# A change to a kernel

A Trainium2 kernel in raw Bass. Each change is traced through the code before it is run; then its result is given, and at the end why.

## The inputs

From the reference program:

~~~python
kernel_name = 'mk_flamingo_gated_d1_seqx_r8_3669c9'
~~~

The reference program's inputs, by name, type and shape:

~~~text
x: float32 [32, 128, 128]
ctx_1024: float32 [32, 120, 128]
mask_SxS2_ik0: int32 [128, 120]
g_xattn: float32 [1]
g_ffn: float32 [1]
L0_xattn_Wq: float32 [128, 128]
L0_xattn_bq: float32 [128]
L0_xattn_Wk: float32 [128, 128]
L0_xattn_bk: float32 [128]
L0_xattn_Wv: float32 [128, 128]
L0_xattn_bv: float32 [128]
L0_xattn_Wo: float32 [128, 128]
L0_xattn_bo: float32 [128]
L0_ffn_gate_w: float32 [128, 8]
L0_ffn_gate_b: float32 [8]
L0_ffn_w1: float32 [8, 128, 512]
L0_ffn_b1: float32 [8, 512]
L0_ffn_w2: float32 [8, 512, 128]
L0_ffn_b2: float32 [8, 128]
~~~

## The kernel

This version passes the check below. Parts that the changes do not touch are left out, as marked.

~~~python
from contextlib import ExitStack
import concourse.bass as bass
from concourse import mybir
F32 = mybir.dt.float32
F32R = mybir.dt.float32r
I32 = mybir.dt.int32
U32 = mybir.dt.uint32
ALU = mybir.AluOpType
ACT = mybir.ActivationFunctionType
AX_X = mybir.AxisListType.X
B, LQ, D = 32, 128, 128
LK = 120
NH, DK = 16, 8
NE, FF = 8, 512
NC = FF // 128
GB = 4
NG = B // GB
HG = 4
NHG = NH // HG
NP = GB * NHG
TOK = GB * LQ
# ... lines 22 to 30 left out
SB = (6, 2)
NB = len(SB)
SB0 = [sum(SB[:b]) for b in range(NB)]
LAST = [SB0[b] + SB[b] for b in range(NB)]
TS = 256
TH = TS // 128
NTB = [(2 * n * TOK + NE * (TS - 1)) // TS for n in SB]
N0 = [sum(NTB[:b]) for b in range(NB + 1)]
NTM = max(NTB)
CAP = [n * TOK for n in SB]
NJ = max(CAP) // TS
ROWS = [NE * c + NE * TS for c in CAP]
W_B1 = FF + NC * D
W_B2 = W_B1 + NC
WROW = W_B2 + D
NW = 4
NZ = 6
# ... lines 48 to 57 stand in the diff
SUBS = [2 * TH * (n + 1) for n in NTB]
CA = NC // TH
PAIRS = 4
DRAIN_PAIRS = {32: 4, 33: 4, 34: 4, 35: 4, 36: 4, 37: 4}
NEVER = 10 ** 6
def round_plan():
    subs, pre, k = {}, {}, 0
    for b in range(NB):
        j, k = 0, max(k, GB * (LAST[b] + 1) + 5)
        if k < NR:
            pre[k - 1] = b
        while j < SUBS[b] and k < NR:
            n = 2 * DRAIN_PAIRS.get(k, PAIRS)
            subs[k] = [(b, i) for i in range(j, min(j + n, SUBS[b]))]
            j, k = j + n, k + 1
    return subs, pre
PLAN, PRE = round_plan()
ROUND_OF = {key: k for k, keys in PLAN.items() for key in keys}
PLANNED = [sum(1 for key in ROUND_OF if key[0] == b) for b in range(NB)]
FIRST_SUB = min(PLAN, default=B)
LAST_U = min(NHG * (FIRST_SUB - 1) + 1, NHG * B - 1)
STEPS = [(b, i) for b in range(NB) for i in [o[0] for o in OPENING] + list(range(SUBS[b] // 2))]
# ... lines 80 to 85 left out
def rows_out(i):
    return i - TH if i >= TH else None
ZT_THROUGH = [sum(1 for key in STEPS[:m + 1] if rows_in(*key)) for m in range(len(STEPS))]
YO_THROUGH = [sum(1 for key in STEPS[:m + 1] if rows_out(key[1]) is not None) for m in range(len(STEPS))]
STEP_OF_ROWS = {(b, q): m for m, (b, i) in enumerate(STEPS) for q in rows_in(b, i)}
def step_round(b, i):
    if i < 0:
        return min([k for k, c in PRE.items() if c == b], default=NEVER)
    return ROUND_OF.get((b, 2 * i + 1), NEVER)
LATE_STEP = min(m for m, key in enumerate(STEPS) if step_round(*key) >= LATE)
LATE_U = min(TH * N0[b] + i for b in range(NB) for i in range(TH * NTB[b]) if ROUND_OF.get((b, 2 * i), NEVER) >= LATE)
# ... lines 97 to 102 left out
def tile_of(n):
    b = max(b for b in range(NB) if N0[b] <= n)
    return b, n - N0[b]
def rows_of(q):
    b, i = tile_of(q // TH)
    return b, TH * i + q % TH
def in_u(n):
# ... lines 110 to 116 stand in the diff
    G, p = divmod(k, GB)
    found = []
    for one in EXTRAS[p]:
        F = G + one[1] if one else -1
        if one and (0 < F if one[0] in FIRST else 0 <= F) and F < NG:
# ... lines 122 to 133 left out
def wait(eng, sem, value):
    if value > 0:
        eng.wait_ge(sem, value)
def build(nc, x, ctx, mask, g_x, g_f, wq, bq, wk, bk, wv, bv, wo, bo, gate_w, gate_b, w1, b1, w2, b2,
          ident, sel, iota, hmask, out):
    with ExitStack() as es:
        def sb(name, shape, dt=F32):
            return es.enter_context(nc.sbuf_tensor(name, shape, dt))
        def ps(name):
# ... lines 143 to 150 stand in the diff
        ctx_sb = sb("ctx_sb", [LK, B, D])
        I = sb("I", [128, 128])
        I_r = sb("I_r", [128, 128], F32R)
# ... lines 154 to 159 stand in the diff
        one_f = sb("one_f", [128, 128])
        jt = sb("jt", [128, NJ])
        ones = sb("ones", [128, 128], F32R)
        ebase = sb("ebase", [128, NB, NE])
# ... lines 164 to 167 left out
        mask_i = sb("mask_i", [128, LK], I32)
# ... lines 169 to 179 left out
        wv_sb = sb("wv_sb", [128, D])
        bv_sb = sb("bv_sb", [128, 1])
        bvb = sb("bvb", [128, 128])
        wo_sb = sb("wo_sb", [128, D])
        bo_sb = sb("bo_sb", [128, D])
# ... lines 185 to 187 left out
        b2t = sb("b2t", [NE, D])
# ... lines 189 to 192 left out
        rstd1 = sb("rstd1", [128, 2, GB])
        stat2 = sb("stat2", [128, GB, 6])
# ... lines 195 to 201 stand in the diff
        Kb = sb("Kb", [128, 2, HG, KEYS])
        Kt = sb("Kt", [128, KEYS])
# ... lines 204 to 206 left out
        P = sb("P", [128, 4, HG, LK])
        PT = sb("PT", [LK, NPT, HG * LQ])
        orec = sb("orec", [128, LQ])
        OT = sb("OT", [128, TOK])
        xb = sb("xb", [128, GB, D])
# ... lines 212 to 215 left out
        idx = sb("idx", [128, GB, 8], U32)
        idxf = sb("idxf", [128, GB, 2])
# ... lines 218 to 221 left out
        pw = sb("pw", [128, NG, 2, GB])
        hot = sb("hot", [128, NG, 2, GB, NE])
        Mh = sb("Mh", [128, GB, NE], F32R)
        CU = sb("CU", [128, B + NB, NE], F32R)
# ... lines 226 to 237 stand in the diff
        tend = sb("tend", [128, NE, NE])
# ... lines 239 to 255 stand in the diff
        Eb = ps("E")
        Ob = ps("O")
# ... lines 258 to 265 left out
        zs_clear = [sem(f"zs_clear{b}") for b in range(NB)]
        out_done = sem("out_done")
        prep_dve = sem("prep_dve")
        prep_pool = sem("prep_pool")
# ... lines 270 to 289 left out
        rstd2_done = sem("rstd2_done")
        z2_done = sem("z2_done")
# ... lines 292 to 295 left out
        table_step = sem("table_step")
        tot_read = sem("tot_read")
        scat = [sem(f"scat{r}") for r in range(2)]
        w_in = [sem(f"w_in{r}") for r in range(NW)]
        z_in = [sem(f"z_in{r}") for r in range(NZ)]
        zt_done = sem("zt_done")
        u_ready = sem("u_ready")
# ... lines 303 to 309 stand in the diff
        N_FIRST = 16 * 8
        N_CONST = 16 * 10
        N_WPK = 16 * (NE + 3)
        X_PARTS = ((GB, 2 * GB), (2 * GB, B))
        C_PARTS = ((0, GB), (GB, 2 * GB), (2 * GB, B))
        def group_x(G):
            return X[:, G * GB:(G + 1) * GB, :]
        def batch_x(G, i):
            return X[:, G * GB + i, :]
        def bank(*key):
            return Sb[ENTRY[key]] if ENTRY[key] < NHG else Eb
        def ready(eng, *key):
            eng.wait_ge(e_ready, ENTRY[key] + 1)
        def freed(eng, *key):
            eng.wait_ge(e_free, ENTRY[key] + 1)
        def copied(eng, n):
            if n >= 0 and n % NHG:
                eng.wait_ge(pt_act, (NHG - 1) * (n // NHG) + n % NHG)
            elif n >= 0:
                eng.wait_ge(pt_dve, n // NHG + 1)
        def t_bank(n):
            return Ub if in_u(n) else Tb
        def u_bank(a):
# ... lines 333 to 342 stand in the diff
            sp.dma_start(I[:], ident).then_inc(in_first, 16)
            for dst, src in ((wk_sb[:], wk[:, :, 0:32]), (bk_raw[:], bk), (wq_sb[:], wq[:, :, 0:32]), (bq_raw[:], bq),
                             (hm[:], hmask), (wv_sb[:], wv)):
                sp.dma_start(dst, src).then_inc(in_first, 16)
            b0, b1_ = C_PARTS[0]
            sp.dma_start(ctx_sb[:, b0:b1_, :], ctx[b0:b1_].rearrange("b k d -> k b d")).then_inc(in_ctx[0], 16)
            sp.dma_start(mask_i[:], mask).then_inc(in_const, 16)
            for dst, src in ((gx, g_x), (gf, g_f), (bo_sb, bo), (bg_sb, gate_b), (iota_sb, iota)):
                sp.dma_start(dst[:], src.partition_broadcast(128)).then_inc(in_const, 16)
            for dst, src in ((wo_sb[:], wo), (bv_sb[:], bv), (wg_sb[:], gate_w), (b2_sb[:], b2)):
                sp.dma_start(dst, src).then_inc(in_const, 16)
            for r, (b0, b1_) in enumerate(X_PARTS):
# ... lines 355 to 364 stand in the diff
                        sp.dma_start(wpk[e, :, FF:W_B1].rearrange("p (c d) -> p c d", c=NC),
                                     w2[e].rearrange("(c p) d -> p c d", p=128)).then_inc(wpk_done, 16)
                    sp.dma_start(wpk[:, :, W_B1:W_B2].rearrange("e p c -> p e c"),
                                 b1.rearrange("p (e c) -> p e c", e=NE)).then_inc(wpk_done, 16)
                    sp.wait_ge(b2t_done, 1)
                    sp.dma_start(b2d, b2t[:]).then_inc(b2d_done, 16)
                    sp.wait_ge(b2d_done, 16)
                    sp.dma_start(wpk[:, :, W_B2:WROW].rearrange("e p d -> p e d"),
                                 b2d.partition_broadcast(128)).then_inc(wpk_done, 16)
# ... lines 374 to 380 stand in the diff
            def load_z(n):
                b, i = tile_of(n)
                if i == 0:
                    for q in range(2):
                        sp.wait_ge(scat[q], 16 * 2 * GB * ((LAST[b] + 1 - q) // 2))
                if n >= NZ:
                    c, j = tile_of(n - NZ)
                    sp.wait_ge(zt_done, ZT_THROUGH[STEP_OF_ROWS[c, TH * j + TH - 1]])
# ... lines 389 to 420 stand in the diff
            def entry(*key):
                if ENTRY[key] >= len(FIRST):
                    pe.wait_ge(e_free, ENTRY[key])
                return bank(*key)
            def z_entry(G):
                a = entry("Z", G)
                pe.wait_ge(z1_done, G + 1)
                for i in range(GB):
                    last = nc.tensor.transpose(a[:, i * LQ:(i + 1) * LQ], z1[:, i, :], I[:])
                last.then_inc(e_ready, 1)
            def c_entry(G):
                a = entry("C", G)
                pe.wait_ge(in_ctx[min(G, 2)], 16)
                for i in range(GB):
                    last = nc.tensor.transpose(a[:, i * LK:(i + 1) * LK], ctx_sb[:, G * GB + i, :], I[0:LK, 0:LK])
                last.then_inc(e_ready, 1)
# ... lines 437 to 444 left out
            def v_entry(G):
                a = entry("V", G)
                freed(pe, "C", G)
                for i in range(GB):
                    last = mm(a[0:LK, i * D:(i + 1) * D], cT[:, i * LK:(i + 1) * LK], wv_sb[:], start=True, stop=True)
                last.then_inc(e_ready, 1)
# ... lines 451 to 467 left out
            def transposes(n):
                pe.wait_ge(s_free, n + 1)
                copied(pe, prior_t(n))
                for j in range(HG):
                    last = nc.tensor.transpose(t_bank(n)[0:LK, j * LQ:(j + 1) * LQ], P[:, n % 4, j, :], I[:])
                last.then_inc(t_ready, 1)
            begun = {"batches": 0, "step": None}
            def steps_read():
                if begun["step"] is not None:
                    wait(pe, yo_done, YO_THROUGH[begun["step"]])
                    wait(pe, zt_done, ZT_THROUGH[begun["step"]])
            def values(k):
# ... lines 480 to 486 left out
                for g in range(NHG):
                    for j in range(HG):
                        mm(Ob[32 * j:32 * j + 32, 0:LQ], Vm[:, G % 2, i * HG + j, 32 * g:32 * g + 32],
                           PT[:, (NHG * k + g) % NPT, j * LQ:(j + 1) * LQ],
                           start=(g == 0), stop=(g == NHG - 1), tile_position=(0, 32 * j))
            def sums(k):
                steps_read()
                begun["batches"] = k + 1
                for g in range(NHG):
                    for j in range(HG):
                        last = mm(Ob[32 * j:32 * j + 32, LQ:2 * LQ], oneV[:, g, :],
                                  PT[:, (NHG * k + g) % NPT, j * LQ:(j + 1) * LQ],
                                  start=(g == 0), stop=(g == NHG - 1), tile_position=(0, 32 * j))
                last.then_inc(pv_done, 1)
            def proj_entry(G):
                a = entry("PROJ", G)
                pe.wait_ge(o_free, at(G, GB, GB) + 1)
                for i in range(GB):
                    last = mm(a[:, i * D:(i + 1) * D], OT[:, i * LQ:(i + 1) * LQ], wo_sb[:], start=True, stop=True)
                last.then_inc(e_ready, 1)
            def z2_entry(F):
# ... lines 508 to 514 stand in the diff
                freed(pe, "Z2", F)
                for i in range(GB):
                    last = mm(a[:, i * NE:(i + 1) * NE], z2T[:, i * LQ:(i + 1) * LQ], wg_sb[:], start=True, stop=True)
                last.then_inc(e_ready, 1)
            def rank_entry(F):
                a, c0 = entry("RANK", F), F * GB + sb_of(F)
                pe.wait_ge(route_step, at(F, ROUTE, R_COUNT))
                mm(a[:, 0:GB * NE], tri[:], Mh[:].rearrange("p i e -> p (i e)"), start=True, stop=False)
                last = mm(a[:, 0:GB * NE], ones[:], CU[:, c0:c0 + GB, :].rearrange("p i e -> p (i e)"), start=False,
                          stop=True)
                if F + 1 in LAST:
                    last = mm(a[:, GB * NE:(GB + 1) * NE], ones[:], CU[:, c0 + GB, :], start=True, stop=True)
                last.then_inc(e_ready, 1)
            entries = {"Z": z_entry, "C": c_entry, "K": k_entry, "Q": q_entry, "V": v_entry, "PROJ": proj_entry,
                       "Z2": z2_entry, "GATE": gate_entry, "RANK": rank_entry}
            def first_product(b, i):
                n, a = N0[b] + i // TH, TH * N0[b] + i
                pe.wait_ge(w_in[n % NW], 16 * (n // NW + 1))
                pe.wait_ge(zt_done, ZT_THROUGH[STEP_OF_ROWS[b, TH * (i // TH) + TH - 1]])
                before = prior(a, late_u)
                if before is not None:
# ... lines 536 to 540 left out
                for c in range(CA):
                    h = i % TH * CA + c
                    last = mm(u_bank(a)[:, c * TS:(c + 1) * TS], wbuf[:, n % NW, h * 128:(h + 1) * 128],
                              zT[:, n % 2, :], start=True, stop=True)
                last.then_inc(u_ready, 1)
            def y_step(b, i):
# ... lines 547 to 549 left out
                if before is not None:
                    wait(pe, yo_done, YO_THROUGH[before])
                    wait(pe, zt_done, ZT_THROUGH[before])
                if m == LATE_STEP:
                    pe.wait_ge(s_free, NHG * B)
# ... lines 555 to 557 left out
                q = rows_out(i)
                if q is not None:
                    n, h = N0[b] + q // TH, q % TH
                    pe.wait_ge(h_done, NC * (n + 1))
                    for c in range(NC):
                        last = mm(y[:, 2 * 128:3 * 128], H[:, n % 2, c, h * 128:(h + 1) * 128],
                                  wbuf[:, n % NW, FF + c * D:FF + (c + 1) * D], start=(c == 0), stop=(c == NC - 1))
                for q in rows_in(b, i):
# ... lines 566 to 572 stand in the diff
                    i, q = divmod(j, 2)
                    if q == 1:
                        y_step(b, i)
                    elif i < TH * NTB[b]:
                        first_product(b, i)
            def round_(k):
                ks = PLAN.get(k, [])
                old, new = 0 <= k - 1 < B, k + 1 < B
                first, middle, last = entries_of(k)
# ... lines 582 to 588 left out
                for g in range(NHG - 1):
# ... lines 590 to 592 left out
                    if k < B:
# ... lines 594 to 613 left out
            nc.tensor.transpose(Tb[0:NE, 0:D], b2_sb[:], I[:]).then_inc(b2p_ready, 1)
            pe.wait_ge(prep_dve, 13)
            mm(Ob[:, 0:D], bvb[:], wo_sb[:], start=True, stop=True).then_inc(bvo_ready, 1)
# ... lines 617 to 630 left out
        def _(act):
            def exps(n):
                act.wait_ge(max_done, n + 1)
                wait(act, t_ready, n - 3)
# ... lines 635 to 639 left out
            def copy_pt(n):
                act.wait_ge(t_ready, n + 1)
                wait(act, pv_done, n // NHG - 1)
                nc.scalar.copy(PT[:, n % NPT, :], t_bank(n)[0:LK, :]).then_inc(pt_act, 1)
            def evict(name, G):
# ... lines 645 to 652 left out
                elif name == "K":
                    ready(act, *key)
                    wait(act, kb_done, G)
# ... lines 656 to 662 left out
            def hidden(b, i):
                n, a = N0[b] + i // TH, TH * N0[b] + i
                act.wait_ge(u_ready, a + 1)
                if n >= 2:
                    c, j = tile_of(n - 2)
                    act.wait_ge(y_ready, STEP[c, TH * (j + 1) + TH - 1] + 1)
                for c in range(CA):
                    h = i % TH * CA + c
                    nc.scalar.activation(H[:, n % 2, h, :], u_bank(a)[:, c * TS:(c + 1) * TS], ACT.Relu,
                                         bias=wbuf[:, n % NW, W_B1 + h:W_B1 + h + 1]).then_inc(h_done, 1)
# ... lines 673 to 677 left out
            def round_(k):
                ks = PLAN.get(k, [])
                G, p = divmod(k, GB)
                first, _, last = entries_of(k)
# ... lines 682 to 712 left out
            nc.scalar.copy(b2t[:], Tb[0:NE, 0:D]).then_inc(b2t_done, 1)
# ... lines 714 to 719 left out
        def _(pool):
            def rstd(mv, r, done, G):
                nc.gpsimd.tensor_tensor(r[:, 0, :], mv[:, :, 1], eps4[:], ALU.add).then_inc(done, 1)
                pool.wait_ge(done, at(G, 2, 1))
                nc.gpsimd.tensor_tensor(r[:, 1, :], r[:, 0, :], mhalf4[:], ALU.pow).then_inc(done, 1)
            def normalise(dst, G, mv, r, done, r_done):
                pool.wait_ge(r_done, at(G, 2, 2))
                for i in range(GB):
                    ins = nc.gpsimd.tensor_scalar(dst[:, i, :], batch_x(G, i), mv[:, i, 0:1], r[:, 1, i:i + 1],
                                                  ALU.subtract, ALU.mult)
                ins.then_inc(done, 1)
            def masked_keys(G):
# ... lines 732 to 734 left out
                for j in range(HG):
                    ins = nc.gpsimd.tensor_scalar(Kb[:, G % 2, j, :], Kt[:], hm[:, j:j + 1], None, ALU.mult)
                ins.then_inc(kb_done, 1)
            def residual_base(G):
                if G >= 1:
                    freed(pool, "PROJ", G - 1)
                nc.gpsimd.tensor_tensor(xb[:], group_x(G), bo_sb[:].unsqueeze(1).broadcast_to((128, GB, D)),
                                        ALU.add).then_inc(xb_done, 1)
            def scatter(F, part, parts):
                if part == 0:
                    b = sb_of(F)
                    if F in SB0:
                        pool.wait_ge(zs_clear[b], 16)
                    pool.wait_ge(z2_done, F + 1)
                    pool.wait_ge(route_step, at(F, ROUTE, R_POS))
                for i in range(GB):
                    for k in range(2):
                        if (2 * i + k) * parts // (2 * GB) != part:
                            continue
# ... lines 754 to 771 stand in the diff
                if 0 <= G + F < NG and G + F + 1 not in LAST:
                    for part in parts:
                        scatter(G + F, part, GB)
                if p == 2 and 0 <= G - 1 < NG:
                    pool.wait_ge(ln2_step, at(G - 1, 2, 2))
# ... lines 777 to 783 stand in the diff
                if p == 2 and G + 1 < NG:
                    masked_keys(G + 1)
                if p == 3 and G + 2 < NG:
                    pool.wait_ge(ln1_step, at(G + 2, 2, 2))
                    rstd(mv1, rstd1, rstd1_done, G + 2)
                    ready(pool, "Z", G + 1)
# ... lines 790 to 799 stand in the diff
            nc.gpsimd.memset(oneV[:], 0.0).then_inc(const_done, 1)
            pool.wait_ge(const_done, 1)
            for g in range(NHG):
                nc.gpsimd.memset(oneV[:, g, DK * g:DK * g + DK], 1.0)
            nc.gpsimd.memset(Vm[:], 0.0).then_inc(const_done, 1)
            pool.wait_ge(const_done, 2)
            for G in range(2):
                pool.wait_ge(ln1_step, at(G, 2, 2))
                rstd(mv1, rstd1, rstd1_done, G)
                if G == 0:
                    normalise(z1, 0, mv1, rstd1, z1_done, rstd1_done)
                    masked_keys(0)
                else:
                    ready(pool, "Z", 0)
                    normalise(z1, 1, mv1, rstd1, z1_done, rstd1_done)
            pool.wait_ge(prep_dve, 16)
# ... lines 816 to 823 stand in the diff
            def apart():
                v.memset(spare[0:1, :], 0.0)
            def stats(stat, mv, G, step):
                for i in range(GB):
                    ins = v.bn_stats(stat[:, i, :], batch_x(G, i))
# ... lines 829 to 842 left out
            def row_max(n):
# ... lines 844 to 846 left out
                v.tensor_reduce(nmax[:, n % 4, :], Sb[n % NHG][:, 0:HG * LK].rearrange("p (j k) -> p j k", j=HG),
                                AX_X, ALU.max, negate=True).then_inc(max_done, 1)
            def copy_pt(n):
                dve.wait_ge(t_ready, n + 1)
                wait(dve, pv_done, n // NHG - 1)
                v.tensor_copy(PT[:, n % NPT, :], t_bank(n)[0:LK, :]).then_inc(pt_dve, 1)
            def unload(k):
                dve.wait_ge(pv_done, k + 1)
                G, i = divmod(k, GB)
                v.reciprocal(orec[:], Ob[:, LQ:2 * LQ]).then_inc(orec_done, 1)
# ... lines 857 to 859 left out
                v.tensor_tensor(OT[:, i * LQ:(i + 1) * LQ], Ob[:, 0:LQ], orec[:], ALU.mult).then_inc(o_free, 1)
            def residual(G):
                ready(dve, "PROJ", G)
                dve.wait_ge(xb_done, G + 1)
                v.tensor_tensor(group_x(G), bank("PROJ", G)[:].rearrange("p (i d) -> p i d", i=GB), xb[:],
                                ALU.add).then_inc(e_free, 1)
            def route(F, part):
                count = [(0, 0, ROUTE_1, R_COUNT, R_COUNT, R_POS)[part]]
                def then(ins, needed=True):
                    count[0] += 1
                    ins.then_inc(route_step, 1)
                    if needed:
                        dve.wait_ge(route_step, at(F, ROUTE, count[0]))
                if part == 0:
                    ready(dve, "GATE", F)
                    v.tensor_tensor(gs[:], bank("GATE", F)[:, 0:GB * NE].rearrange("p (i e) -> p i e", i=GB),
                                    bg_sb[:].unsqueeze(1).broadcast_to((128, GB, NE)),
                                    ALU.add).then_inc(e_free, 1)
                elif part == 1:
# ... lines 879 to 889 left out
                    assert count[0] == ROUTE_1
                elif part == 2:
                    dve.wait_ge(route_step, at(F, ROUTE, ROUTE_1))
                    c0 = F * GB + sb_of(F)
                    for k in range(2):
                        ins = v.tensor_tensor(hot[:, F, k, :, :], iota_sb[:].unsqueeze(1).broadcast_to((128, GB, NE)),
                                              idxf[:, :, k].unsqueeze(2).broadcast_to((128, GB, NE)), ALU.is_equal)
                    then(ins)
                    then(v.tensor_tensor(Mh[:], hot[:, F, 0, :, :], hot[:, F, 1, :, :], ALU.add))
                    for i in range(GB):
                        then(v.tensor_tensor(CU[:, c0 + i + 1, :], CU[:, c0 + i, :].bitcast(F32),
                                             Mh[:, i, :].bitcast(F32), ALU.add))
                    assert count[0] == R_COUNT
                elif part == 3:
                    ready(dve, "RANK", F)
                    ins = v.tensor_tensor(pe8[:], bank("RANK", F)[:, 0:GB * NE].rearrange("p (i e) -> p i e", i=GB),
                                          ebase[:, sb_of(F), :].unsqueeze(1).broadcast_to((128, GB, NE)), ALU.add)
                    if F + 1 in LAST:
                        ins = v.tensor_copy(tot[:], bank("RANK", F)[:, GB * NE:(GB + 1) * NE])
                    ins.then_inc(e_free, 1)
                elif part == 4:
# ... lines 911 to 916 stand in the diff
                    dve.wait_ge(ediff_done, F + 1)
                    then(v.tensor_scalar(esum[:], ediff[:], 1.0, None, ALU.add))
                    then(v.reciprocal(prec[:], esum[:]))
                    then(v.tensor_scalar(pw[:, F, 0, :], prec[:], tf[:, 0:1], None, ALU.mult))
                    then(v.tensor_tensor(pw[:, F, 1, :], pw[:, F, 0, :], ediff[:], ALU.mult), False)
# ... lines 922 to 928 stand in the diff
                    if needed:
                        dve.wait_ge(table_step, NTAB * b + count[0])
                if part == 0:
                    freed(dve, "RANK", SB0[b] + BG - 1)
                    v.tensor_tensor(tcmp[:], jt[:].unsqueeze(1).broadcast_to((128, NE, NJ)),
                                    tot[:].unsqueeze(2).broadcast_to((128, NE, NJ)),
                                    ALU.is_lt).then_inc(tot_read, 1)
                    dve.wait_ge(tot_read, b + 1)
                    then(v.tensor_reduce(nt8[:], tcmp[:], AX_X, ALU.add))
                    then(v.tensor_tensor(tend[:], upto[:], nt8[:].unsqueeze(1).broadcast_to((128, NE, NE)), ALU.mult))
                    then(v.tensor_reduce(end8[:], tend[:], AX_X, ALU.add))
                    assert count[0] == 3
                elif part == 1:
                    then(v.tensor_tensor(icmp[:, 0:NT, :], end8[:].unsqueeze(1).broadcast_to((128, NT, NE)),
# ... lines 943 to 967 stand in the diff
                y = y_bank(m)
                dve.wait_ge(y_ready, m + 1)
# ... lines 970 to 975 stand in the diff
                    elif len(rows) == 2:
                        ins = v.tensor_copy(zT[:], y[:, 2 * 128:4 * 128].rearrange("p (h q) -> p h q", h=2))
                    else:
                        ins = v.tensor_copy(zT[:, n % 2, h * 128:(h + 1) * 128], y[:, 3 * 128:4 * 128])
                    ins.then_inc(zt_done, 1)
# ... lines 981 to 988 stand in the diff
                    i, q = divmod(j, 2)
                    if q == 1:
                        y_step(b, i)
# ... lines 992 to 1001 stand in the diff
                G, p = divmod(k, GB)
                first, middle, _ = entries_of(k)
                if k < B:
# ... lines 1005 to 1008 left out
                if 0 <= k - 1 < B:
                    unload(k - 1)
                step(ks[1:2])
                if k < B:
# ... lines 1013 to 1015 left out
                if p < 3 and 0 <= G - 2 < NG:
                    route(G - 2, {0: 2, 1: 4, 2: 5}[p])
                if p == 1 and G - 2 == NG - 1:
                    route(G - 2, 5)
                step(ks[3:4])
                if p == 1 and G - 1 in LAST:
                    table(sb_of(G - 2), 0)
                    if G >= NG:
                        table(sb_of(G - 2), 1)
                step(ks[5:6])
# ... lines 1026 to 1038 stand in the diff
                if p == 1 and 0 <= G - 1 < NG:
                    freed(dve, "PROJ", G - 1)
                    apart()
                    stats(stat2, mv2, G - 1, ln2_step)
                if p == 2 and G + 2 < NG:
# ... lines 1044 to 1046 left out
                if p == 3 and 0 <= G - 1 < NG:
# ... lines 1048 to 1057 left out
            isq = 1.0 / float(DK) ** 0.5
            stats(stat1, mv1, 0, ln1_step)
            made(v.tensor_scalar(wq_sb[:], wq_sb[:], isq, None, ALU.mult), False)
            for g in range(NHG):
                r = slice(32 * g, 32 * g + 32)
                v.tensor_scalar(bqn[r, :], bq_raw[r, g:g + 1], isq, None, ALU.mult)
                ins = v.tensor_copy(bkn[r, :], bk_raw[r, g:g + 1])
            made(ins)
            made(v.tensor_copy(I_r[:], I[:]), False)
            dve.wait_ge(in_const, N_CONST)
            made(v.tensor_scalar(mbias[:], mask_i[:], 0.0, MASKED, ALU.is_equal, ALU.mult))
            made(v.tensor_reduce(mtmp[:, 0:1], mbias[:], AX_X, ALU.max))
            made(v.tensor_scalar(mtmp[:, 1:2], mtmp[:, 0:1], 0.0, None, ALU.is_equal))
            made(v.reciprocal(mtmp[:, 2:3], mtmp[:, 1:2]))
            made(v.tensor_tensor(mtmp[:, 3:4], mtmp[:, 1:2], mtmp[:, 2:3], ALU.mult), False)
            made(v.tensor_copy(mb_r[:], mbias[:]), False)
# ... lines 1074 to 1081 stand in the diff
            made(v.tensor_scalar(tri[:], tri_i[:], 0.0, None, ALU.is_gt), False)
            for b in range(NB):
                v.tensor_scalar(ebase[:, b, :], it[:, 0:NE], float(CAP[b]), float(TS), ALU.mult, ALU.add)
            v.tensor_scalar(jt[:], it[:, 0:NJ], float(TS), None, ALU.mult)
            made(v.tensor_tensor(upto[:], it[:, 0:NE].unsqueeze(1).broadcast_to((128, NE, NE)),
                                 it[:, 0:NE].unsqueeze(2).broadcast_to((128, NE, NE)), ALU.is_le))
# ... lines 1088 to 1090 left out
            v.scalar_tensor_tensor(bo_sb[:], Ob[:, 0:D], mtmp[:, 3:4], bo_sb[:], ALU.mult, ALU.add).then_inc(o_free, 1)
# ... lines 1092 to 1096 left out
            for b in range(NB):
                if PLANNED[b] == 0:
                    for i, _ in OPENING:
# ... lines 1100 to 1109 stand in the diff
           L0_ffn_b1, L0_ffn_w2, L0_ffn_b2):
    import numpy as np
    import concourse.bacc as bacc
    from concourse.bass_utils import run_bass_kernel_spmd
    r = np.arange(128)
    rows = np.stack([(4 * (r // 8 % 4) + g) * DK + r % DK for g in range(NHG)])
    def stacked(w):
        return np.ascontiguousarray(np.transpose(np.asarray(w)[rows], (2, 0, 1)))
    def stacked_bias(b):
        return np.ascontiguousarray(np.asarray(b)[rows].T)
# ... lines 1120 to 1125 left out
    arrays = {
# ... lines 1127 to 1129 left out
        "wv": c(a(L0_xattn_Wv).T), "bv": c(a(L0_xattn_bv).reshape(D, 1)),
# ... lines 1131 to 1144 left out
    res = run_bass_kernel_spmd(nc, [named], core_ids=[0])
    return res.results[0]["out_0"]
~~~

## The check

Each version is built for the chip and then run in the instruction-level simulator with its race detector on. The run must end, and the outputs must be finite and agree with the reference within bounds. A version can fail by a data race, a semaphore race, a deadlock, NaN or inf, wrong values, a read of memory that it has not written, or a refusal by the build. The simulator fills memory that was never written with NaN and refuses most reads of bytes that still belong to an earlier tile.

## Change 1, to the kernel above

~~~diff
--- before.py
+++ after.py
@@ -48,10 +48,15 @@
 ROUTE_1, ROUTE = 4, 17
 R_COUNT = 10
 R_POS = 13
-NTAB, TAB_AT = 17, 11
-NYG = 16
+NTAB = 10
+ZW, Z_TOK, Z_EXP = D + 4, D, D + 1
+TRASH = 2
+NYO = 6
+UB = GB // 2
+NU = B // UB
+NYG = 4
 NPT = 8
-ZROW = 8 * D
+ZROW = 8 * ZW
 NIT = 48
 LEAD = TH + 1
 OPENING = ((-2, (0, 1)), (-1, (2,))) if TH == 2 else ((-1, (0, 1)),)
@@ -110,7 +115,8 @@
     return n % 2 == 1 and n <= LAST_U
 def prior_t(n):
     return max([m for m in range(max(n - 3, 0), n) if in_u(m) == in_u(n)], default=-1)
-NGATHER = 2 * B
+RESULTS_AT = 3
+COMBINE_FROM = 24
 def sb_of(F):
     return max(b for b in range(NB) if SB0[b] <= F)
 def entries_of(k):
@@ -143,8 +149,8 @@
             return es.enter_context(nc.psum_tensor(name, [128, 512], F32))
         def sem(name):
             return es.enter_context(nc.semaphore(name))
-        zs = [nc.dram_tensor(f"zs{b}", [ROWS[b], D], F32, kind="Internal").ap() for b in range(NB)]
-        ys = [nc.dram_tensor(f"ys{b}", [NTB[b] * TS, D], F32, kind="Internal").ap() for b in range(NB)]
+        zs = [nc.dram_tensor(f"zs{b}", [ROWS[b], ZW], F32, kind="Internal").ap() for b in range(NB)]
+        res = nc.dram_tensor("res", [TRASH + 2 * B * LQ, D], F32, kind="Internal").ap()
         wpk = nc.dram_tensor("wpk", [NE, 128, WROW], F32, kind="Internal").ap()
         b2d = nc.dram_tensor("b2d", [NE, D], F32, kind="Internal").ap()
         X = sb("X", [128, B, D])
@@ -154,6 +160,8 @@
         iota_sb = sb("iota_sb", [128, NE])
         it_i = sb("it_i", [128, NIT], I32)
         it = sb("it", [128, NIT])
+        tok_i = sb("tok_i", [128, B], I32)
+        tokf = sb("tokf", [128, B])
         tri_i = sb("tri_i", [128, 128], I32)
         tri = sb("tri", [128, 128], F32R)
         zero = sb("zero", [128, ZROW])
@@ -195,7 +203,7 @@
         mv2 = sb("mv2", [128, GB, 2])
         rstd2 = sb("rstd2", [128, 2, GB])
         z1 = sb("z1", [128, GB, D])
-        z2 = sb("z2", [128, 2, GB, D])
+        z2 = sb("z2", [128, 2, GB, ZW])
         z1T = sb("z1T", [128, TOK])
         cT = sb("cT", [128, KEYS])
         Q = sb("Q", [128, 2, TOK])
@@ -226,12 +234,6 @@
         pe8 = sb("pe8", [128, GB, NE])
         pm = sb("pm", [128, 2, GB, NE])
         posf = sb("posf", [128, NG, 2, GB])
-        st8 = sb("st8", [128, NE])
-        corr = sb("corr", [128, NE])
-        hcor = sb("hcor", [128, max(SB) * 2 * GB, NE])
-        ycor = sb("ycor", [128, max(SB) * 2 * GB])
-        ysum = sb("ysum", [128, max(SB) * 2 * GB])
-        ypos = sb("ypos", [128, NG, 2, GB], U32)
         posu = sb("posu", [128, NG, 2, GB], U32)
         tcmp = sb("tcmp", [128, NE, NJ])
         nt8 = sb("nt8", [128, NE])
@@ -239,17 +241,18 @@
         end8 = sb("end8", [128, NE])
         icmp = sb("icmp", [128, NTM, NE])
         imul = sb("imul", [128, NTM, NE])
-        exf = sb("exf", [128, NTM])
+        exf = sb("exf", [128, NB, NTM])
         stf = sb("stf", [128, NTM])
         rowa = sb("rowa", [128, NTM])
         rowt = sb("rowt", [128, NTM])
         tab = sb("tab", [128, NB, 2, NTM], I32)
         wbuf = sb("wbuf", [128, NW, WROW])
-        zin = sb("zin", [128, NZ, TH, D])
+        zin = sb("zin", [128, NZ, TH, ZW])
         zT = sb("zT", [128, 2, TS])
         H = sb("H", [128, 2, NC, TS])
-        yo = sb("yo", [128, 2, TH, D])
-        yg = sb("yg", [128, NYG, D])
+        yo = sb("yo", [128, NYO, TH, D])
+        dpos = sb("dpos", [128, NYO + 2, TH], U32)
+        yg = sb("yg", [128, NYG, UB, 2, D])
         spare = sb("spare", [128, 1])
         Sb = [ps(f"S{g}") for g in range(NHG)]
         Tb = ps("T")
@@ -303,7 +306,7 @@
         h_done = sem("h_done")
         y_ready = sem("y_ready")
         yo_done = sem("yo_done")
-        y_out = [sem(f"y_out{r}") for r in range(2)]
+        y_out = [sem(f"y_out{r}") for r in range(NYO)]
         yg_in = [sem(f"yg_in{r}") for r in range(NYG)]
         comb_done = sem("comb_done")
         block = es.enter_context(nc.Block())
@@ -333,10 +336,11 @@
             return Tb if late_u(a) else Ub
         def y_bank(m):
             return Sb[0] if late_step(m) else Ob
-        def stores_before(b, i, r):
-            return sum(1 for n in range(N0[b] + i) if n % 2 == r)
-        def gathers_before(b):
-            return 2 * GB * SB0[b]
+        def stored(eng, tiles):
+            for r in range(NYO):
+                wait(eng, y_out[r], 16 * TH * ((tiles - r + NYO - 1) // NYO))
+        def unit_x(u):
+            return X[:, u * UB:(u + 1) * UB, :]
         @block.sync
         def _(sp):
             sp.dma_start(X[:, 0:GB, :], x[0:GB].rearrange("b q d -> q b d")).then_inc(in_first, 16)
@@ -355,10 +359,10 @@
                 sp.dma_start(X[:, b0:b1_, :], x[b0:b1_].rearrange("b q d -> q b d")).then_inc(in_x[r], 16)
                 c0, c1 = C_PARTS[r + 1]
                 sp.dma_start(ctx_sb[:, c0:c1, :], ctx[c0:c1].rearrange("b k d -> k b d")).then_inc(in_ctx[r + 1], 16)
-            sp.wait_ge(prep_pool, 3)
+            sp.wait_ge(prep_pool, 4)
             for b in range(NB):
-                sp.dma_start(zs[b].rearrange("(p n r) d -> p n (r d)", p=128, r=ZROW // D),
-                             zero[:].unsqueeze(1).broadcast_to((128, ROWS[b] // 128 * D // ZROW, ZROW))).then_inc(zs_clear[b], 16)
+                sp.dma_start(zs[b].rearrange("(p n r) d -> p n (r d)", p=128, r=ZROW // ZW),
+                             zero[:].unsqueeze(1).broadcast_to((128, ROWS[b] // 128 * ZW // ZROW, ZROW))).then_inc(zs_clear[b], 16)
                 if b == 0:
                     sp.dma_start(wpk[:, :, 0:FF], w1).then_inc(wpk_done, 16)
                     for e in range(NE):
@@ -374,7 +378,7 @@
             def load_w(n):
                 b, i = tile_of(n)
                 if i == 0:
-                    sp.wait_ge(table_step, NTAB * b + TAB_AT)
+                    sp.wait_ge(table_step, NTAB * (b + 1))
                 wait(sp, yo_done, TH * (n - NW + 1))
                 e = sp.value_load(tab[0:1, b, 1, i:i + 1], min_val=0, max_val=NE - 1)
                 sp.dma_start(wbuf[:, n % NW, :], wpk[bass.ds(e, 1)].squeeze(0)).then_inc(w_in[n % NW], 16)
@@ -389,32 +393,46 @@
                 row = sp.value_load(tab[0:1, b, 0, i:i + 1], min_val=0, max_val=ROWS[b] - TS)
                 sp.dma_start(zin[:, n % NZ, :, :], zs[b][bass.ds(row, TS)].rearrange("(h p) d -> p h d", p=128)
                              ).then_inc(z_in[n % NZ], 16)
-            def store(b, i):
-                n = N0[b] + i
-                sp.wait_ge(yo_done, TH * (n + 1))
-                sp.dma_start(ys[b][i * TS:(i + 1) * TS].rearrange("(h p) d -> p h d", p=128),
-                             yo[:, n % 2, :, :]).then_inc(y_out[n % 2], 16)
-            def result(G):
-                sp.wait_ge(comb_done, 2 * GB * (G + 1))
-                sp.dma_start(out[G * GB:(G + 1) * GB].rearrange("b q d -> q b d"), group_x(G)).then_inc(out_done, 16)
+            def load_results(u):
+                if u >= NYG:
+                    sp.wait_ge(comb_done, 2 * UB * (u - NYG + 1))
+                r0 = TRASH + 2 * LQ * UB * u
+                sp.dma_start(yg[:, u % NYG, :, :, :].rearrange("p i k d -> p i (k d)"),
+                             res[r0:r0 + 2 * LQ * UB].rearrange("(i p k) d -> p i (k d)", p=LQ, k=2)
+                             ).then_inc(yg_in[u % NYG], 16)
+            def result(u):
+                sp.wait_ge(comb_done, 2 * UB * (u + 1))
+                sp.dma_start(out[u * UB:(u + 1) * UB].rearrange("b q d -> q b d"), unit_x(u)).then_inc(out_done, 16)
             sp.wait_ge(wpk_done, N_WPK)
-            w_next = z_next = 0
+            w_next = z_next = u_next = 0
             for b in range(NB):
-                for i in range(-1, NTB[b]):
-                    if i >= 0:
-                        store(b, i)
+                for i in range(NTB[b]):
                     known = N0[b + 1]
-                    if b + 1 < NB and ROUND_OF.get((b, 2 * TH * (i + 2) - 1), NEVER) > GB * (LAST[b + 1] + 1) + 1:
+                    if b + 1 < NB and ROUND_OF.get((b, 2 * TH * (i + 1) - 1), NEVER) > GB * (LAST[b + 1] + 1) + 1:
                         known = N0[b + 2]
-                    while w_next < min(N0[b] + i + 1 + NW, known):
+                    while w_next < min(N0[b] + i + NW, known):
                         load_w(w_next)
                         w_next += 1
-                    while z_next < min(N0[b] + i + 1 + NZ, known):
+                    while z_next < min(N0[b] + i + NZ, known):
                         load_z(z_next)
                         z_next += 1
-            for G in range(NG):
-                result(G)
-            sp.wait_ge(out_done, 16 * NG)
+                    if b and i >= RESULTS_AT:
+                        if u_next == 0:
+                            stored(sp, N0[b])
+                        while u_next < min(NYG + 2 * (i - RESULTS_AT), 2 * SB0[b]):
+                            load_results(u_next)
+                            u_next += 1
+            while u_next < 2 * SB0[-1]:
+                load_results(u_next)
+                u_next += 1
+            for u in range(u_next):
+                result(u)
+            stored(sp, N0[NB])
+            for u in range(u_next, NU):
+                load_results(u)
+            for u in range(u_next, NU):
+                result(u)
+            sp.wait_ge(out_done, 16 * NU)
         @block.tensor
         def _(pe):
             mm = nc.tensor.matmul
@@ -508,7 +526,7 @@
                 a = entry("Z2", F)
                 pe.wait_ge(z2_done, F + 1)
                 for i in range(GB):
-                    last = nc.tensor.transpose(a[:, i * LQ:(i + 1) * LQ], z2[:, F % 2, i, :], I[:])
+                    last = nc.tensor.transpose(a[:, i * LQ:(i + 1) * LQ], z2[:, F % 2, i, 0:D], I[:])
                 last.then_inc(e_ready, 1)
             def gate_entry(F):
                 a = entry("GATE", F)
@@ -566,7 +584,7 @@
                     n, h = N0[b] + q // TH, q % TH
                     c0 = 3 if i != OPENING[0][0] else 2 + (TH * N0[b] + q) % 2
                     pe.wait_ge(z_in[n % NZ], 16 * (n // NZ + 1))
-                    last = nc.tensor.transpose(y[:, c0 * 128:(c0 + 1) * 128], zin[:, n % NZ, h, :], I[:])
+                    last = nc.tensor.transpose(y[:, c0 * 128:(c0 + 1) * 128], zin[:, n % NZ, h, 0:D], I[:])
                 last.then_inc(y_ready, 1)
             def pair(keys):
                 for b, j in keys:
@@ -754,18 +772,15 @@
                         nc.gpsimd.indirect_dma_start(
                             out=zs[sb_of(F)], out_offset=bass.IndirectOffsetOnAxis(ap=posu[:, F, k, i:i + 1], axis=0),
                             in_=z2[:, F % 2, i, :], in_offset=None).then_inc(scat[F % 2], 16)
-            def gather(n):
-                i, k = divmod(n, 2)
-                b = sb_of(i // GB)
-                if n == 2 * GB * SB0[b]:
-                    pool.wait_ge(table_step, NTAB * (b + 1))
-                    for q in range(2):
-                        pool.wait_ge(y_out[q], 16 * stores_before(b, NTB[b], q))
-                wait(pool, comb_done, n - NYG + 1)
+            def scatter_out(b, i):
+                q = rows_out(i)
+                if q is None:
+                    return
+                n, h = N0[b] + q // TH, q % TH
+                pool.wait_ge(yo_done, TH * N0[b] + q + 1)
                 nc.gpsimd.indirect_dma_start(
-                    out=yg[:, n % NYG, :], out_offset=None, in_=ys[b],
-                    in_offset=bass.IndirectOffsetOnAxis(ap=ypos[:, i // GB, k, i % GB:i % GB + 1], axis=0),
-                ).then_inc(yg_in[n % NYG], 16)
+                    out=res, out_offset=bass.IndirectOffsetOnAxis(ap=dpos[:, n % (NYO + 2), h:h + 1], axis=0),
+                    in_=yo[:, n % NYO, h, :], in_offset=None).then_inc(y_out[n % NYO], 16)
             def round_(k):
                 G, p = divmod(k, GB)
                 F, parts = SCATTERS[p]
@@ -777,7 +792,7 @@
                     rstd(mv2, rstd2, rstd2_done, G - 1)
                     if G >= 3:
                         pool.wait_ge(scat[(G - 1) % 2], 16 * 2 * GB * ((G - 1) // 2))
-                    normalise(z2[:, (G - 1) % 2, :, :], G - 1, mv2, rstd2, z2_done, rstd2_done)
+                    normalise(z2[:, (G - 1) % 2, :, 0:D], G - 1, mv2, rstd2, z2_done, rstd2_done)
                 if G - 1 in LAST:
                     for part in LAST_SCATTERS[p] if G < NG else range(GB) if p == 1 else ():
                         scatter(G - 2, part, GB)
@@ -790,10 +805,14 @@
                     normalise(z1, G + 2, mv1, rstd1, z1_done, rstd1_done)
                 if p == 3 and G < NG:
                     residual_base(G)
+                for b, j in PLAN.get(k, []):
+                    if j % 2:
+                        scatter_out(b, j // 2)
             nc.gpsimd.memset(eps4[:], EPS)
             nc.gpsimd.memset(mhalf4[:], -0.5)
             nc.gpsimd.iota(it_i[:], pattern=[[1, NIT]], base=0, channel_multiplier=0).then_inc(prep_pool, 1)
             nc.gpsimd.iota(tri_i[:], pattern=[[1, 128]], base=0, channel_multiplier=-1).then_inc(prep_pool, 1)
+            nc.gpsimd.iota(tok_i[:], pattern=[[2 * LQ, B]], base=TRASH, channel_multiplier=2).then_inc(prep_pool, 1)
             nc.gpsimd.memset(zero[:], 0.0).then_inc(prep_pool, 1)
             for b in range(NB):
                 nc.gpsimd.memset(CU[:, SB0[b] * GB + b, :].bitcast(F32), 0.0)
@@ -816,8 +835,10 @@
             pool.wait_ge(o_free, 1)
             for k in range(NR):
                 round_(k)
-            for n in range(NGATHER):
-                gather(n)
+            for b in range(NB):
+                for j in range(PLANNED[b], SUBS[b]):
+                    if j % 2:
+                        scatter_out(b, j // 2)
         @block.vector
         def _(dve):
             v = nc.vector
@@ -911,6 +932,9 @@
                     freed(dve, "RANK", F)
                     then(v.tensor_tensor(pm[:], hot[:, F, :, :, :], pe8[:].unsqueeze(1).broadcast_to((128, 2, GB, NE)), ALU.mult))
                     then(v.tensor_reduce(posf[:, F, :, :], pm[:], AX_X, ALU.add))
+                    dve.wait_ge(z2_done, F + 1)
+                    v.tensor_copy(z2[:, F % 2, :, Z_TOK], tokf[:, F * GB:(F + 1) * GB])
+                    v.tensor_copy(z2[:, F % 2, :, Z_EXP], idxf[:, :, 0])
                     then(v.tensor_copy(posu[:, F, :, :], posf[:, F, :, :]), False)
                     assert count[0] == R_POS
                 else:
@@ -922,7 +946,7 @@
                     assert count[0] == ROUTE
             def table(b, part):
                 NT, BG = NTB[b], SB[b]
-                count = [(0, 3, 7, 13)[part]]
+                count = [(0, 3, 7)[part]]
                 def then(ins, needed=True):
                     count[0] += 1
                     ins.then_inc(table_step, 1)
@@ -943,25 +967,14 @@
                                          it[:, 0:NT].unsqueeze(2).broadcast_to((128, NT, NE)), ALU.is_le))
                     then(v.tensor_tensor(imul[:, 0:NT, :], icmp[:, 0:NT, :], nt8[:].unsqueeze(1).broadcast_to((128, NT, NE)),
                                          ALU.mult), False)
-                    then(v.tensor_reduce(exf[:, 0:NT], icmp[:, 0:NT, :], AX_X, ALU.add))
+                    then(v.tensor_reduce(exf[:, b, 0:NT], icmp[:, 0:NT, :], AX_X, ALU.add))
                     then(v.tensor_reduce(stf[:, 0:NT], imul[:, 0:NT, :], AX_X, ALU.add))
                     assert count[0] == 7
                 elif part == 2:
-                    then(v.scalar_tensor_tensor(rowa[:, 0:NT], exf[:, 0:NT], float(CAP[b] // TS), it[:, 0:NT], ALU.mult, ALU.add))
-                    then(v.tensor_scalar(tab[:, b, 1, 0:NT], exf[:, 0:NT], float(NE - 1), None, ALU.min), False)
+                    then(v.scalar_tensor_tensor(rowa[:, 0:NT], exf[:, b, 0:NT], float(CAP[b] // TS), it[:, 0:NT], ALU.mult, ALU.add))
+                    v.tensor_scalar(tab[:, b, 1, 0:NT], exf[:, b, 0:NT], float(NE - 1), None, ALU.min)
                     then(v.tensor_tensor(rowt[:, 0:NT], rowa[:, 0:NT], stf[:, 0:NT], ALU.subtract))
-                    then(v.tensor_scalar(tab[:, b, 0, 0:NT], rowt[:, 0:NT], float(TS), float(TS), ALU.mult, ALU.add))
-                    then(v.tensor_tensor(st8[:], end8[:], nt8[:], ALU.subtract))
-                    then(v.scalar_tensor_tensor(corr[:], st8[:], float(TS), ebase[:, b, :], ALU.mult, ALU.subtract))
-                    assert count[0] == 13
-                else:
-                    gs_of = slice(SB0[b], SB0[b] + BG)
-                    m = BG * 2 * GB
-                    then(v.tensor_tensor(hcor[:, 0:m, :], hot[:, gs_of, :, :, :].rearrange("p g k i e -> p (g k i) e"),
-                                         corr[:].unsqueeze(1).broadcast_to((128, m, NE)), ALU.mult))
-                    then(v.tensor_reduce(ycor[:, 0:m], hcor[:, 0:m, :], AX_X, ALU.add))
-                    then(v.tensor_tensor(ysum[:, 0:m], ycor[:, 0:m], posf[:, gs_of, :, :].rearrange("p g k i -> p (g k i)"), ALU.add))
-                    then(v.tensor_copy(ypos[:, gs_of, :, :].rearrange("p g k i -> p (g k i)"), ysum[:, 0:m]), False)
+                    then(v.tensor_scalar(tab[:, b, 0, 0:NT], rowt[:, 0:NT], float(TS), float(TS), ALU.mult, ALU.add), False)
                     assert count[0] == NTAB
             def y_step(b, i):
                 m = STEP[b, i]
@@ -970,6 +983,9 @@
                 rows = rows_in(b, i)
                 if rows:
                     n, h = N0[b] + rows[-1] // TH, rows[-1] % TH
+                    if h == TH - 1:
+                        v.scalar_tensor_tensor(dpos[:, n % (NYO + 2), :], zin[:, n % NZ, :, Z_EXP], exf[:, b, n - N0[b]:n - N0[b] + 1],
+                                               zin[:, n % NZ, :, Z_TOK], ALU.not_equal, ALU.add)
                     wait(dve, u_ready, TH * (n - 1))
                     if len(rows) == 2 and TH == 2:
                         ins = v.tensor_copy(zT[:, n % 2, :], y[:, 2 * 128:4 * 128])
@@ -981,8 +997,8 @@
                 q = rows_out(i)
                 if q is not None:
                     n, h = N0[b] + q // TH, q % TH
-                    wait(dve, y_out[n % 2], 16 * stores_before(b, q // TH, n % 2))
-                    v.tensor_tensor(yo[:, n % 2, h, :], y[:, 2 * 128:3 * 128], wbuf[:, n % NW, W_B2:WROW],
+                    wait(dve, y_out[n % NYO], 16 * TH * (n // NYO))
+                    v.tensor_tensor(yo[:, n % NYO, h, :], y[:, 2 * 128:3 * 128], wbuf[:, n % NW, W_B2:WROW],
                                     ALU.add).then_inc(yo_done, 1)
             def step(keys):
                 for b, j in keys:
@@ -992,10 +1008,11 @@
             def combine(m):
                 i, k = divmod(m, 2)
                 G, r = divmod(i, GB)
-                dve.wait_ge(yg_in[m % NYG], 16 * (m // NYG + 1))
+                u = i // UB
+                dve.wait_ge(yg_in[u % NYG], 16 * (u // NYG + 1))
                 if k:
                     dve.wait_ge(comb_done, m)
-                v.scalar_tensor_tensor(batch_x(G, r), yg[:, m % NYG, :], pw[:, G, k, r:r + 1], batch_x(G, r),
+                v.scalar_tensor_tensor(batch_x(G, r), yg[:, u % NYG, i % UB, k, :], pw[:, G, k, r:r + 1], batch_x(G, r),
                                        ALU.mult, ALU.add).then_inc(comb_done, 1)
             def round_(k):
                 ks = PLAN.get(k, [])
@@ -1026,13 +1043,10 @@
                 if p == 1 and G - 1 in LAST and G >= NG:
                     table(sb_of(G - 2), 2)
                 step(ks[7:8])
-                if p == 1 and G - 1 in LAST and G >= NG:
-                    table(sb_of(G - 2), 3)
                 if p == 2 and G - 1 in LAST and G < NG:
                     table(sb_of(G - 2), 1)
                 if p == 3 and G - 1 in LAST and G < NG:
                     table(sb_of(G - 2), 2)
-                    table(sb_of(G - 2), 3)
                 if k in PRE:
                     for i, _ in OPENING:
                         y_step(PRE[k], i)
@@ -1074,8 +1088,9 @@
             dve.wait_ge(tanh_done, 2)
             made(v.tensor_scalar(wo_sb[:], wo_sb[:], tx[:, 0:1], None, ALU.mult), False)
             made(v.tensor_scalar(bo_sb[:], bo_sb[:], tx[:, 0:1], None, ALU.mult), False)
-            dve.wait_ge(prep_pool, 3)
+            dve.wait_ge(prep_pool, 4)
             v.memset(one_f[:], 1.0)
+            v.tensor_copy(tokf[:], tok_i[:])
             made(v.tensor_copy(it[:], it_i[:]))
             made(v.tensor_scalar(bvb[:], one_f[:], bv_sb[:, 0:1], None, ALU.mult), False)
             made(v.tensor_copy(ones[:], one_f[:]), False)
@@ -1100,10 +1115,12 @@
                         y_step(b, i)
                 for j in range(PLANNED[b], SUBS[b]):
                     step([(b, j)])
-                    if b == NB - 1 and j >= 24 and j % 3 and c < 2 * GB * SB0[b]:
-                        combine(c)
-                        c += 1
-            for n in range(c, NGATHER):
+                    if b == NB - 1 and j >= COMBINE_FROM:
+                        for _ in range(2 if j % 2 else 1):
+                            if c < 2 * GB * SB0[b]:
+                                combine(c)
+                                c += 1
+            for n in range(c, 2 * B):
                 combine(n)
 def kernel(x, ctx_1024, mask_SxS2_ik0, g_xattn, g_ffn, L0_xattn_Wq, L0_xattn_bq, L0_xattn_Wk, L0_xattn_bk,
            L0_xattn_Wv, L0_xattn_bv, L0_xattn_Wo, L0_xattn_bo, L0_ffn_gate_w, L0_ffn_gate_b, L0_ffn_w1,
~~~

### Trace

1. The diff, hunk by hunk.
- Constants: NTAB 17 to 10, ZW = 132, Z_TOK = 128, Z_EXP = 129, TRASH = 2, NYO = 6, UB = 2, NU = 16, NYG = 4, ZROW = 8*ZW. NGATHER becomes RESULTS_AT = 3 and COMBINE_FROM = 24.
- DRAM: `zs` widens to ZW columns, and `ys` is replaced by `res`.
- SBUF: new `tok_i`, `tokf`, `dpos`. `z2`, `zin`, `yo`, `exf` grow, `yg` is reshaped, and the correction buffers go.
- Semaphores: `y_out` has six entries and `yg_in` has four. `stored` and `unit_x` are new.
- SP: zero fill by ZW, `load_w` waits for the whole table, `store` goes, and `load_results(u)` and `result(u)` come in with a new loop.
- PE: transposes read columns 0:D of `z2` and `zin`.
- Pool: `gather` becomes `scatter_out`, plus an iota and `prep_pool` 4.
- DVE: tags into `z2`, a shorter table, `dpos` in `y_step`, `yo` slot n % 6, and `combine` by unit with a new tail rate.

2. Sizes. TOK = 512. NTB[0] = (6144 + 2040)//256 = 31 and NTB[1] = (2048 + 2040)//256 = 15. N0 = 0, 31, 46. SUBS = 128 and 64. ROWS = 26624 and 10240. The zero fill gives 208*132//1056 = 26 repeats and 80*132//1056 = 10, both exact. SBUF growth includes `yo` +4096, `zin` +192, `z2` +128 and `zero` +128 bytes, less `hcor` 1536 and smaller items; `yg` stays at 8192. The full total cannot be formed from the printed lines.

3. Addresses. `tok_i` is 2 + 256*b + 2*p. `dpos` adds (first expert != tile expert), so an expert pair fills rows 2t+2 and 2t+3. `load_results` starts at 2 + 512*u and splits `(i p k)`, which matches. A padding row has tag 0 and expert 0, so it lands in row 0 or 1, which is never loaded. Do duplicate trash writes matter? Only for data nobody reads. `pw[:, G, k, r]` matches k. Values close.

4. Table counts. Part 0 makes 3. Part 1 ends at 7. Part 2 makes three counted instructions: rowa, rowt and tab 0. That is 10 = NTAB. The uncounted `tab[:, b, 1]` write precedes the last increment on DVE, whose queue is strict FIFO. The count closes.

5. Tag columns. `dve.wait_ge(z2_done, F + 1)` precedes both tag copies, and `scatter` waits `route_step` R_POS, whose increment follows them. Slot reuse is covered because `normalise` waits `scat` when G >= 3. But `normalise` writes 0:D and the tags write 128 and 129. Who writes 130 and 131? No printed line does, yet `in_=z2[:, F % 2, i, :]` carries all 132. Those words travel to `zs` and then to `zin`. The consumers read 0:D, Z_TOK and Z_EXP only, so the fill never enters arithmetic or `res`. This is a real unwritten read by a DMA. Whether the simulator stops on an unconsumed NaN copy is not settled by the printed lines.

6. `dpos` ring of 8. The opening takes rows 0, 1 and 2, so step i appears to take row i+3 (the body of `rows_in` is left out). Row 2n+1 enters at step 2n-2, and that step writes `dpos[n % 8]`, the slot of tile n-8. The wait `y_out[n % NYO]` covering tile n-8 is the one for tile n-2, whose row 2n-4 leaves at the same step 2n-2, after the `dpos` write. Earlier waits cover tile n-9 only. In the tail no other printed Pool-to-DVE wait exists. The reuse is therefore unordered by one tile, although Pool would normally be far ahead. This is a possible race.

7. `yo` ring. The value 16*TH*(n//6) requires both halves of every earlier tile in that slot. `scatter_out` waits `yo_done` TH*N0 + q + 1. `stored(sp, 31)` gives slot 0 a count of (31+5)//6 = 6 tiles (0, 6, ..., 30) and slot 1 a count of 35//6 = 5. These are correct. Later block 1 stores could raise the same semaphores while SP waits, but DVE withholds the next `yo` tile in a slot until the previous one is complete. Block 1 increments therefore cannot replace missing block 0 ones.

8. The new SP loop, b = 1. At trip i it loads w tiles below local i+4, then `load_results` up to min(4 + 2*(i-3), 12). `load_results(u)` for u >= 4 waits `comb_done` 4*(u-3). This puts SP behind DVE combines before it may load later weights. Does a cycle form?
- i = 3: u = 0..3 need no combine.
- i = 4: u = 5 needs 8.
- i = 5: u = 7 needs 16.
- i = 6: u = 9 needs 24.
- i = 7: u = 11 needs 32.

9. What DVE can reach while SP sits at each trip. PE `first_product(b, s)` waits `w_in` for tile s//2. In `pair`, key j = 2s comes before `y_step(s)` at j = 2s+1. DVE combines from j = 24, one on an even j and two on an odd j.
- SP at i = 4: tiles 0..7 loaded and tile 8 missing. PE stops at s = 16, j = 32. DVE finishes j = 24..32, making 4*3 + 1 = 13 >= 8.
- i = 5: tile 9 missing, stop at j = 36. DVE makes 6*3 + 1 = 19 >= 16.
- i = 6: tile 10 missing, stop at j = 40. DVE makes 25 >= 24.
- i = 7: tile 11 missing, s = 22, stop at j = 44. DVE makes 10*3 + 1 = 31, but 32 is needed.

10. Check of that last trip. Tile 11 is loaded only when `w_next < N0[b] + i + NW` admits it, at i = 8. The bound `known` is 46 and is not the limit. SP is still inside trip 7, waiting `comb_done >= 32` for u = 11, which 11 < min(12, 12) admits. DVE has performed combines 0..30 and next calls `step([(1, 45)])`, that is `y_step(22)`, which waits `y_ready`. That comes from PE `y_step(22)`, behind `first_product(22)` and its `w_in` wait for tile 11.

11. Can another combine slip in? `combine` is called only in this DVE tail, and c starts before it. Combine 31 needs unit 31//4 = 7, already loaded, so data is not the limit; program order is. Could block 1 be planned in rounds? `round_plan` starts it at max(k, 4*9+5 = 41). NR is left out, but DRAIN_PAIRS ends at 37. The PE tail lines are also left out; `pair` fixes the order inside each key list. On this order SP waits for DVE, DVE for PE, and PE for SP.

12. Remaining waits. `yg` reuse waits for all four combines of the old unit. `result(u)` waits for its four combines, and the final `out_done` is 16*16. The later `while u_next < 12` is never reached.

13. Weighing. The three-way wait at SP trip 7 follows from counts alone and holds on every schedule: 31 combines against 32. The unwritten `z2` columns come earlier, but only as unused cargo in a DMA, and would take precedence if the simulator stops on them. The `dpos` reuse is an ordering gap that is secondary. The forecast is a hang in block 1 of the tail.

Verdict before the run: it deadlocks (chance of passing: 12 in 100).

### Result

The version read memory that it had not written, or went out of bounds.

~~~text
RuntimeError: Attempt to read data for sbuf tensor z2 (id: 56) accessed memory that's partially uninitialized
~~~

## Trying a fix

Step 5 found this fault: `z2`, the tensor in the message, gets columns 0:D and the two tags, but the scatter reads all ZW = 132. A repair must leave no unwritten column; narrowing ZW to D + 2 needs no fill and no ordering.

~~~diff
--- before.py
+++ after.py
@@ -50,5 +50,5 @@
 R_POS = 13
 NTAB = 10
-ZW, Z_TOK, Z_EXP = D + 4, D, D + 1
+ZW, Z_TOK, Z_EXP = D + 2, D, D + 1
 TRASH = 2
 NYO = 6
~~~

Every row of `z2` then has 130 columns, all written before R_POS lets `scatter` start. The zero fill stays exact, 208 * 130 / 1040 = 26 and 80 * 130 / 1040 = 10 repeats, and SBUF use only shrinks. The repair does not touch the wait of 31 combines against 32 in steps 9 to 11, nor the `dpos` reuse in step 6, so one of those will probably show next. Chance of passing: 6 in 100.

The patched version failed with a data race.

~~~text
RaceCondition: Single-core race (core 0)
WRITE(res) without proper synchronization with prior op WRITE(res) that updates y_out5 to 16, but this WRITE only waited on y_out5 >= 0. Both are SDMA packets (numbered per (queue, engine) ring, over the whole run, in the order their producers registered them): prior is packets on SWDGE queue 0 (qPoolDynamic) engines 9,10,11,12,13,14,15 (#66 on engine 0); current is packets on SWDGE queue 0 (qPoolDynamic) engines 0,1,2,3,4,5,6,7,8,9,10,11,12,13,14,15 (#67 on engine 0): the two DMAs spray these bytes over their engines differently (or the simulator does not know which engine moves which byte of [cut]
[cut]
~~~

### A second try, on top of the first

The first fault is gone; a data race it hid now shows. Both writes to `res` come from `scatter_out`: `y_out5` first reaches 16 with half 0 of tile 5, and the other write waited only for 0, so it is likely half 1. Real pairs own distinct rows, but step 3 sends every padding row to row 0 or 1. The change's shared TRASH rows thus overlap, and one Pool queue orders no writes; the message is cut after that. A repair that keeps the shared TRASH rows needs an order between any two stores that write them, across tiles too. Waiting for the preceding store's full count gives it without new tables. The patch also closes two faults already traced: the `dpos` reuse of step 6, by a ring of nine, and the 31 against 32 of steps 9 to 11, by RESULTS_AT = 4.

~~~diff
--- before.py
+++ after.py
@@ -116,5 +116,5 @@
 def prior_t(n):
     return max([m for m in range(max(n - 3, 0), n) if in_u(m) == in_u(n)], default=-1)
-RESULTS_AT = 3
+RESULTS_AT = 4
 COMBINE_FROM = 24
 def sb_of(F):
@@ -252,5 +252,5 @@
         H = sb("H", [128, 2, NC, TS])
         yo = sb("yo", [128, NYO, TH, D])
-        dpos = sb("dpos", [128, NYO + 2, TH], U32)
+        dpos = sb("dpos", [128, NYO + 3, TH], U32)
         yg = sb("yg", [128, NYG, UB, 2, D])
         spare = sb("spare", [128, 1])
@@ -779,6 +779,9 @@
                 n, h = N0[b] + q // TH, q % TH
                 pool.wait_ge(yo_done, TH * N0[b] + q + 1)
+                m = TH * n + h - 1
+                if m >= 0:
+                    pool.wait_ge(y_out[m // TH % NYO], 16 * (TH * (m // TH // NYO) + m % TH + 1))
                 nc.gpsimd.indirect_dma_start(
-                    out=res, out_offset=bass.IndirectOffsetOnAxis(ap=dpos[:, n % (NYO + 2), h:h + 1], axis=0),
+                    out=res, out_offset=bass.IndirectOffsetOnAxis(ap=dpos[:, n % (NYO + 3), h:h + 1], axis=0),
                     in_=yo[:, n % NYO, h, :], in_offset=None).then_inc(y_out[n % NYO], 16)
             def round_(k):
@@ -985,5 +988,5 @@
                     n, h = N0[b] + rows[-1] // TH, rows[-1] % TH
                     if h == TH - 1:
-                        v.scalar_tensor_tensor(dpos[:, n % (NYO + 2), :], zin[:, n % NZ, :, Z_EXP], exf[:, b, n - N0[b]:n - N0[b] + 1],
+                        v.scalar_tensor_tensor(dpos[:, n % (NYO + 3), :], zin[:, n % NZ, :, Z_EXP], exf[:, b, n - N0[b]:n - N0[b] + 1],
                                                zin[:, n % NZ, :, Z_TOK], ALU.not_equal, ALU.add)
                     wait(dve, u_ready, TH * (n - 1))
~~~

Each store now follows the landing of the one before it, so the trash rows are written in order. Slot n % 9 last served tile n - 9, which earlier waits cover. With RESULTS_AT = 4 the trips 5 to 8 need 8, 16, 24 and 32 combines, and DVE can make 19, 25, 31 and 37. Padding rows still repeat inside one DMA, and the left-out lines of the rounds may hide another ordering fault. Chance of passing: 66 in 100.

The patched version passed the check.

The run confirms the whole patch, which was not run on a chip. It tested neither the `dpos` ring nor RESULTS_AT = 4 alone, and the hang that the latter closes rests on left-out PE tail lines. The first forecast was wrong about what would show next. The new wait adds more order than needed: it chains even stores without padding rows and gives up their overlap. Repeated trash indices inside one DMA remain, a place to mend.

## Why change 1 failed

For `z2` the check's own rule decides: a DMA's read of SBUF memory the kernel has not written fails, whether or not the value is used. The narrower row removes the two words that had no writer, and no result changes.

On a chip this read should do no harm by the code: the words pass through `zs` into `zin`, where only `0:D`, `Z_TOK` and `Z_EXP` are read. In the kernel before the change, `z2` had exactly D columns, all of them normalised.

For `res` the deciding rule is on the Trainium skill's page "DMA: Bandwidth & Descriptors": two DMAs on one queue are not ordered in their writes, nothing is ordered across engines, and only the full completion count shows that data has landed. Before the change each store had rows of its own, `ys[b][i * TS:(i + 1) * TS]`, so none had to wait for another. The shared rows are never loaded, since `load_results` starts at TRASH; whichever write lands last, `out` stays the same.

The trace in hindsight. Step 5 found the first cause, then left it open: "Whether the simulator stops on an unconsumed NaN copy is not settled by the printed lines". The check settles it by listing a read of unwritten memory as a failure of its own. Step 13 then ranked the tail hang first, although the first scatter comes in the early rounds, before any tail trip.

Step 3 closed the trash rows on values alone: "Only for data nobody reads". The run after the first try showed that this check's race needs no reader, only two unordered writes to the same bytes. That those bytes are the trash rows follows from the code, since real pairs own distinct rows; the cut message names no row.

The hang arithmetic recounts correctly, 31 combines against 32, but no run reached it, and it rests on the left-out PE tail lines, so "follows from counts alone and holds on every schedule" in step 13 claims too much. In the patched version RESULTS_AT = 4 leaves 37 combines against 32 at trip 8, and at least as many as needed at each earlier trip.

The `dpos` gap of step 6 also recounts correctly, and no run showed it by itself. A ring of nine removes it, because the waits before that write already cover tile n - 9.

To carry over. When a row is padded and a DMA still moves the full row, list the writer of every column, padding included. Under a check that refuses unwritten reads, a column with no writer fails at the first transfer even if nobody uses it. Do the same for a dump row: under a check that reports unordered writes, several DMAs that write it need an order or rows of their own, even if nobody reads it.
